# A change to a kernel

A Trainium2 kernel in raw Bass. Each change is traced through the code before it is run; then its result is given, and at the end why.

## The reference

~~~python
import numpy as np
import jax
import jax.numpy as jnp
def _softmax(x, axis=-1):
    return jax.nn.softmax(x, axis=axis)
def _gelu(x):
    return jax.nn.gelu(x, approximate=True)
def _silu(x):
    return jax.nn.silu(x)
def _sigmoid(x):
    return jax.nn.sigmoid(x)
def _layernorm(x, axis=-1, eps=1e-05):
    m = jnp.mean(x, axis=axis, keepdims=True)
    v = jnp.var(x, axis=axis, keepdims=True)
    return (x - m) / jnp.sqrt(v + eps)
def _scatter_add(tgt, idx, src, axis=0):
    return tgt.at[idx].add(src)
def _segment_sum(src, seg, n):
    return jax.ops.segment_sum(src, seg, n)
kernel_name = 'mk_adj_resnorm_d1_adj_r2_7fc5fe'
def setup_inputs(seed: int=0):
    np.random.seed(seed)
    _w = jnp.asarray
    def _rec_inputs():
        import jax
        import jax.numpy as jnp
        _gk = jax.random.key(seed)
        x = -9.806e-05 + 1 * jax.random.normal(jax.random.fold_in(_gk, 1), (8192, 64), jnp.float32)
        _a = jax.random.bernoulli(jax.random.fold_in(_gk, 2), 0.000244141, (8192, 8192))
        _a = jnp.logical_or(_a, jnp.swapaxes(_a, -1, -2))
        _a = jnp.logical_or(_a, jnp.eye(8192, dtype=bool))
        adj = _a.astype(jnp.int32)
        return (x, adj)
    x, adj = _rec_inputs()
    def _L0_gnn_setup():
        import jax, jax.numpy as jnp
        import numpy as np
        N = 4096
        F_IN = 64
        F_OUT = 64
        NEG_SLOPE = 0.01
        MASK_FILL = -1000000000000.0
        key = jax.random.key(seed)
        k1, k2, k3, k4 = jax.random.split(key, 4)
        x = jax.random.normal(k1, (N, F_IN), dtype=jnp.float32)
        adj_matrix = jax.random.randint(k2, (N, N), 0, 2, dtype=jnp.int32)
        W = jax.random.normal(k3, (F_IN, F_OUT), dtype=jnp.float32) * (1.0 / np.sqrt(F_IN))
        a = jax.random.normal(k4, (2 * F_IN, 1), dtype=jnp.float32) * (1.0 / np.sqrt(2 * F_IN))
        return {'x': x, 'adj_matrix': adj_matrix, 'W': W, 'a': a}
    _L0_gnn_all = _L0_gnn_setup()
    _L0_gnn_in = {k: v for k, v in _L0_gnn_all.items() if k in ('W', 'a')}
    del _L0_gnn_all
    return {'x': x, 'adj': adj, 'L0_gnn_W': _L0_gnn_in['W'], 'L0_gnn_a': _L0_gnn_in['a']}
def reference(x, adj, L0_gnn_W, L0_gnn_a):
    import jax
    import jax.numpy as jnp
    def _L0_gnn_ref(x, adj_matrix, W, a):
        import jax, jax.numpy as jnp
        import numpy as np
        N = 4096
        F_IN = 64
        F_OUT = 64
        NEG_SLOPE = 0.01
        MASK_FILL = -1000000000000.0
        h = x @ W
        a1 = a[:F_OUT, 0]
        a2 = a[F_OUT:, 0]
        f1 = h @ a1
        f2 = h @ a2
        e = jax.nn.leaky_relu(f1[:, None] + f2[None, :], NEG_SLOPE)
        e = jnp.where(adj_matrix > 0, e, MASK_FILL)
        attention = jax.nn.softmax(e, axis=1)
        h_prime = attention @ h
        return jax.nn.elu(h_prime)
    x = _layernorm(x + _L0_gnn_ref(x, adj, L0_gnn_W, L0_gnn_a), axis=-1)
    return x
_drawn_inputs = setup_inputs
def setup_inputs(seed=0):
    import zlib
    import numpy as np
    out = dict(_drawn_inputs(seed))
    spreads = {}
    factors = {}
    for name, (base, spread) in spreads.items():
        noise = np.random.default_rng([zlib.crc32(name.encode()), seed]).standard_normal(out[name].shape)
        drawn = base * np.exp(spread * noise) if base else spread * noise
        out[name] = jnp.asarray(drawn.astype(out[name].dtype))
    for name, factor in factors.items():
        out[name] = (out[name] * factor).astype(out[name].dtype)
    return out
~~~

## The kernel

This version passes the check below. Parts that the changes do not touch are left out, as marked.

~~~python
from contextlib import ExitStack
import numpy as np
import concourse.bass as bass
from concourse import mybir
P = 128
ALU = mybir.AluOpType
ACT = mybir.ActivationFunctionType
AX_X = mybir.AxisListType.X
F32, F16, BF16, I32, U32 = mybir.dt.float32, mybir.dt.float16, mybir.dt.bfloat16, mybir.dt.int32, mybir.dt.uint32
RMAX, RADD = bass.bass_isa.ReduceOp.max, bass.bass_isa.ReduceOp.add
SLOPE = 0.01
EPS = 1e-5
ROWS = 1024
T = ROWS // P
COLS = 1024
B = COLS // P
HALF = T // 2
SCALE = 128.0
BY = {"dve": (0, 4), "act": (1, 5, 6), "pool": (2, 3, 7)}
def gat_layer(nc, x, adj, W, a, out):
    N, F = x.shape
    S = N // ROWS
    NB = N // P
    CH = N // COLS
    PAIRS = CH // 2
    F1 = F + 1
    GC = 2 * F1
    PER_BANK = 512 // GC
    SPANS = [(k, min(k + PER_BANK, T)) for k in range(0, T, PER_BANK)]
    AB = len(SPANS)
    STEPS = 2 * B
# ... lines 32 to 35 left out
    TINY = 2.0 ** -100
    LIMITS = (6.0, 448.0 ** 2, NB * F / 64.0, 2.0 ** 98)
    with ExitStack() as ctx:
        def sb(name, shape, dt):
            return ctx.enter_context(nc.sbuf_tensor(name, shape, dt))
        def sem(name):
            return ctx.enter_context(nc.semaphore(name))
        acc = ctx.enter_context(nc.psum_tensor("acc", [P, 2 * AB, 512], F32))
        turned = ctx.enter_context(nc.psum_tensor("turned", [P, 2, ROWS], BF16))
        ring = sb("ring", [P, 4, HALF, COLS], I32)
        marks = sb("marks", [P, 2, T, COLS], BF16)
        signs = sb("signs", [P, 4, ROWS], BF16)
        edges = sb("edges", [P, 2, 4, ROWS], BF16)
        f1row = sb("f1row", [P, 2, ROWS], F32)
        f1col = sb("f1col", [P, T], F32)
# ... lines 51 to 53 left out
        f2tiny = sb("f2tiny", [P, NB], F32)
# ... lines 55 to 62 left out
        bounds = sb("bounds", [P, 4], F32)
        beyond = sb("beyond", [P, 2], F32)
        flag = sb("flag", [P, 1], I32)
        fmax = sb("fmax", [P, 3], F32)
        hcol = sb("hcol", [P, F1], F32)
        hsum = sb("hsum", [P, 1, F1], F32)
        sums = sb("sums", [P, 2, T, F1], F32)
        xin = sb("xin", [P, T, F], F32)
        dev = sb("dev", [P, T, F], F32)
        tiny = sb("tiny", [P, 6, T, 1], F32)
        pos, neg = edges[:, 0], edges[:, 1]
# ... lines 74 to 81 left out
        alone, recip, mean, var, rstd, work = (tiny[:, i] for i in range(6))
# ... lines 83 to 87 left out
        product_made = sem("product_made")
# ... lines 89 to 91 left out
        parts_ready = {kind: sem(f"parts_ready{kind}") for kind in range(2)}
        f1col_ready, f1row_made, f1row_taken = sem("f1col_ready"), sem("f1row_made"), sem("f1row_taken")
        f2tiny_ready, squares_ready = sem("f2tiny_ready"), sem("squares_ready")
        hcol_ready, hsum_ready = sem("hcol_ready"), sem("hsum_ready")
        turned_done, signs_made = sem("turned_done"), sem("signs_made")
        edges_made, main_done = sem("edges_made"), sem("main_done")
        acc_taken, agg_ready, recip_ready = sem("acc_taken"), sem("agg_ready"), sem("recip_ready")
        xin_loaded, below_ready, exp_ready = sem("xin_loaded"), sem("below_ready"), sem("exp_ready")
        y_ready, var_ready, seed_ready = sem("y_ready"), sem("var_ready"), sem("seed_ready")
        out_ready, dev_free = sem("out_ready"), sem("dev_free")
        last_below, last_exp, last_out = sem("last_below"), sem("last_exp"), sem("last_out")
        bound_ready, bounds_ready, flag_ready = sem("bound_ready"), sem("bounds_ready"), sem("flag_ready")
# ... lines 104 to 111 left out
        var_chain, high_taken = sem("var_chain"), sem("high_taken")
        passed = {nc.sync: sem("passed_sync"), nc.scalar: sem("passed_scalar"), nc.vector: sem("passed_vector"),
                  nc.gpsimd: sem("passed_gpsimd"), nc.tensor: sem("passed_tensor")}
        def flat(rows):
            return rows[:].rearrange("p (g e) f -> p g (e f)", e=HALF)
        def hold(eng, signal, value):
            eng.wait_ge(signal, value).then_inc(passed[eng], 1)
        def at(kind, k):
            return acc[:, AB * kind + k // PER_BANK, GC * (k % PER_BANK):GC * (k % PER_BANK + 1)]
        products = [("wt", 0), ("wa", 0)] + [("xt", g) for g in range(NB // 8)] \
            + [("h", g) for g in range(4)] + [("f1", g) for g in range(4)] + [("h", g) for g in range(4, NB // 4)]
        number = {p: n for n, p in enumerate(products)}
        BANKS = 2 * AB
        def taken(eng, n):
            eng.wait_ge(product_taken["act" if n % 2 else "dve"], n // 2 + 1)
        def take_products(eng, engine, copy):
            for n, (what, g) in enumerate(products):
                if ("act" if n % 2 else "dve") != engine:
                    continue
                bank = acc[:, n % BANKS]
                eng.wait_ge(product_made, n + 1)
                if what == "wt":
                    copy(wt2[:, 0], bank[0:F, 0:F])
                    last = copy(wt2[:, 1], bank[0:F, 0:F])
                elif what == "wa":
                    for r in range(2):
                        rows = slice(F * r, F * r + F)
                        last = copy(wblk[rows, r, F:F + 2], bank[rows, 0:2])
                elif what == "xt":
                    last = copy(xT[:, 4 * P * g:4 * P * (g + 1)], bank)
                elif what == "h":
                    rows = bank[:, 0:4 * (F + 2)].rearrange("p (t f) -> p t f", f=F + 2)
                    copy(h[:, 4 * g:4 * g + 4, 0:F], rows[:, :, 0:F])
                    last = copy(f12[:, 4 * g:4 * g + 4, :], rows[:, :, F:F + 2])
                else:
                    last = copy(f1row[:, g // 2, 512 * (g % 2):512 * (g % 2 + 1)], bank)
                last.then_inc(product_taken[engine], 1)
                yield what, g
        def edges_marked(eng, chunks, tiles=0):
            for name, ks in BY.items():
                count = chunks * len(ks) + sum(k < tiles for k in ks)
                if not (isinstance(count, int) and count == 0):
                    hold(eng, marked[name], count)
        def may_mark(eng, s, c, k):
            hold(eng, adj_loaded[2 * (c % 2) + k // HALF], (s * CH + c - c % 2) * 8 + 16)
            if not (isinstance(s, int) and s == 0 and c < 2):
                hold(eng, turned_done, (s * CH + c - 1) * B)
        def tile_of(c, k):
            return ring[:, 2 * (c % 2) + k // HALF, k % HALF], marks[:, c % 2, k]
        def columns(b):
            first = P * HALF * (b // HALF) + b % HALF
            return slice(first, first + HALF * (P - 1) + 1, HALF)
        def over_supers(eng, one):
            one(0, True, False)
            with eng.Fori(1, S - 1) as s:
                one(s, False, False)
            one(S - 1, False, True)
        def weigh(e, link, kind, c):
            blocks = slice(B * c, B * c + B)
            w = q[:, kind, blocks].rearrange("p (t o) -> p t o", o=1).to_broadcast([P, B, F1])
            high, low = parts[:, blocks, kind, 0:F1], parts[:, blocks, kind, F1:GC]
            link(e.tensor_tensor(wide[:, kind], h[:, blocks], w, ALU.mult))
            link(e.tensor_copy(high, wide[:, kind]))
            return e.tensor_tensor(low, wide[:, kind], high, ALU.subtract)
        def aggregate(e, link, s):
            for kind in range(2):
                last = e.tensor_tensor(sums[:, kind], sums[:, kind],
                                       ab[:, kind, bass.ds(s * T, T)].to_broadcast([P, T, F1]), ALU.mult)
            link(last)
            link(e.tensor_tensor(sums[:, 0], sums[:, 0], sums[:, 1], ALU.add))
            link(e.tensor_scalar(alone, sums[:, 0, :, F:F1], 0.0, None, ALU.is_le))
            link(e.tensor_tensor(sums[:, 1], hsum[:].to_broadcast([P, T, F1]), alone.to_broadcast([P, T, F1]), ALU.mult))
            return e.tensor_tensor(sums[:, 0], sums[:, 0], sums[:, 1], ALU.add)
        def average(e, link):
            link(e.tensor_tensor(num, num, recip.to_broadcast([P, T, F]), ALU.mult))
            return e.tensor_scalar(below, num, 0.0, None, ALU.min)
        def above(e, link):
            link(e.tensor_scalar(num, num, 0.0, -1.0, ALU.max, ALU.add))
            link(e.tensor_tensor(xin[:], xin[:], num, ALU.add))
        def spread(link):
            link(nc.vector.tensor_reduce(mean, xin[:], AX_X, ALU.add))
            link(nc.vector.tensor_scalar(mean, mean, -1.0 / F, None, ALU.mult))
            link(nc.vector.tensor_tensor(dev[:], xin[:], mean.to_broadcast([P, T, F]), ALU.add))
            link(nc.vector.tensor_tensor(below, dev[:], dev[:], ALU.mult))
            link(nc.vector.tensor_reduce(var, below, AX_X, ALU.add))
            return seed(link, var, rstd)
        def seed(link, v, r):
            link(nc.vector.tensor_scalar(v, v, 1.0 / F, EPS, ALU.mult, ALU.add))
            link(nc.vector.tensor_scalar(r.bitcast(I32), v.bitcast(I32), 1, None, ALU.logical_shift_right))
            return nc.vector.tensor_scalar(r.bitcast(I32), r.bitcast(I32), -1.0, float(0x5F3759DF), ALU.mult, ALU.add)
        def newton(e, link, v, r, t):
            for _ in range(3):
                link(e.tensor_tensor(t, r, r, ALU.mult))
                link(e.tensor_tensor(t, t, v, ALU.mult))
                link(e.tensor_scalar(t, t, -0.5, 1.5, ALU.mult, ALU.add))
                link(e.tensor_tensor(r, r, t, ALU.mult))
        def normed(e):
            return e.tensor_tensor(dev[:], dev[:], rstd.to_broadcast([P, T, F]), ALU.mult)
# ... lines 210 to 216 left out
        num, below = sums[:, 0, :, 0:F], sums[:, 1, :, 0:F]
        def where_needed(eng, general):
            eng.wait_ge(flag_ready, 1)
            with eng.If(eng.value_load(flag[0:1, 0:1], min_val=0, max_val=1) > 0):
                general()
        block = ctx.enter_context(nc.Block())
        @block.sync
        def _(sp):
            def load(s, c):
                for half in range(2):
                    edges_marked(sp, s * CH + c - 2, (half + 1) * HALF)
                    src = adj_halves[bass.ds(s, 1), c, half].rearrange("s p e w -> p (s e) w")
                    sp.dma_start(ring[:, 2 * (c % 2) + half], src).then_inc(adj_loaded[2 * (c % 2) + half], 16)
            def rows_in(s):
                if not (isinstance(s, int) and s == 0):
                    hold(sp, out_ready, s)
                sp.dma_start(flat(xin), x_rows[bass.ds(s, 1)].rearrange("s p g w -> p (s g) w")).then_inc(xin_loaded, 16)
            sp.dma_start(w_in[0:F, :], W).then_inc(w_loaded, 16)
            sp.dma_start(w_in[F:2 * F, :], W).then_inc(w_loaded, 16)
# ... lines 236 to 242 left out
            def one(s, first, last):
                for c in range(CH):
                    if not first or c > 1:
                        load(s, c)
                    if c == 1 and not first:
                        rows_in(s - 1)
            over_supers(sp, one)
            rows_in(S - 1)
            sp.wait_ge(last_out, 1)
            sp.dma_start(out_rows[S - 1], flat(dev)).then_inc(dev_free, 16)
            sp.wait_ge(dev_free, 16 * (S + 1))
            def general():
                rows_of = [v.rearrange("(g p e) c -> g p e c", p=P, e=HALF) for v in (adj, x, out)]
                with sp.Fori(0, NB // HALF) as g:
                    with sp.Fori(0, HALF) as e:
                        t = g * HALF + e
                        adj_rows, x_rows, out_rows = (
                            v[bass.ds(g, 1), :, bass.ds(e, 1)].rearrange("g p e c -> p (g e c)") for v in rows_of)
                        sp.dma_start(g_adj, adj_rows).then_inc(g_adj_loaded, 16)
                        sp.dma_start(g_x, x_rows).then_inc(g_x_loaded, 16)
                        hold(sp, g_out_ready, t + 1)
                        sp.dma_start(out_rows, g_dev).then_inc(g_stored, 16)
                        hold(sp, g_stored, t * 16 + 16)
            where_needed(sp, general)
        @block.gpsimd
        def _(pool):
            nc.gpsimd.memset(ident[:], 0.0).then_inc(pool_own, 1)
            pool.wait_ge(pool_own, 1)
            nc.gpsimd.affine_select(out=ident[:], in_=ident[:], compare_op=ALU.not_equal, fill=1.0, base=0,
                                    pattern=[[-1, P]], channel_multiplier=1).then_inc(pool_own, 1)
            pool.wait_ge(pool_own, 2)
            nc.gpsimd.tensor_copy(ident16[:], ident[:])
            nc.gpsimd.memset(wblk[:], 0.0)
            nc.gpsimd.memset(ones[:], 1.0)
            nc.gpsimd.memset(zeros[:].bitcast(F32), 0.0)
            nc.gpsimd.memset(h[:, :, F:F1], 1.0).then_inc(consts_ready, 1)
            def mark(s, c, tiles=BY["pool"]):
                for k in tiles:
                    may_mark(pool, s, c, k)
                    src, dst = tile_of(c, k)
                    nc.gpsimd.tensor_scalar(dst, src, 0, None, ALU.is_le).then_inc(marked["pool"], 1)
            def static_link(ins):
                own[0] += 1
                ins.then_inc(pool_own, 1)
                pool.wait_ge(pool_own, own[0])
            own = [2]
            mark(0, 0)
            mark(0, 1, BY["pool"][:2])
            pool.wait_ge(stat_ready, 1)
            nc.gpsimd.partition_all_reduce(fmax[:, 0:1], stat[:], P, RMAX).then_inc(fmax_ready, 1)
            pool.wait_ge(q_scaled, 1)
            pool.wait_ge(product_made, len(products))
            weigh(nc.gpsimd, static_link, 1, 0).then_inc(parts_ready[1], 1)
            mark(0, 1, BY["pool"][2:])
            LINKS = 4 + 1 + 2 + 12
            def one(s, first, last):
                count = [0]
                def link(ins):
                    count[0] += 1
                    ins.then_inc(pool_own, 1)
                    hold(pool, pool_own, (s - 1) * LINKS + (own[0] + count[0]))
                for c in range(CH):
                    if first and c + 1 < CH:
                        pool.wait_ge(parts_ready[1], c + 1)
                        weigh(nc.gpsimd, static_link, 1, c + 1).then_inc(parts_ready[1], 1)
                    if not (last and c == CH - 1) and not (first and c == 0):
                        mark(s + (c + 1) // CH, (c + 1) % CH)
                    if first and c == 5:
                        pool.wait_ge(hcol_ready, 1)
                        nc.gpsimd.partition_all_reduce(hsum[:, 0], hcol[:], P, RADD).then_inc(hsum_ready, 1)
                    if first:
                        continue
                    if c == 0:
                        hold(pool, acc_taken, s * BANKS)
                        pool.wait_ge(ab_ready, 1)
                        pool.wait_ge(hsum_ready, 1)
                        aggregate(nc.gpsimd, link, s - 1).then_inc(agg_ready, 1)
                    if c == 2:
                        hold(pool, recip_ready, s)
                        average(nc.gpsimd, link).then_inc(below_ready, 1)
                        hold(pool, xin_loaded, s * 16)
                        above(nc.gpsimd, link)
                    if c == 4:
                        hold(pool, exp_ready, s)
                        nc.gpsimd.tensor_tensor(xin[:], xin[:], below, ALU.add).then_inc(y_ready, 1)
                    if c == 5:
                        hold(pool, seed_ready, s)
                        newton(nc.gpsimd, link, var, rstd, work)
                        normed(nc.gpsimd).then_inc(out_ready, 1)
                assert first or count[0] == LINKS
            over_supers(pool, one)
            pool.wait_ge(bound_ready, 2)
            nc.gpsimd.partition_all_reduce(bounds[:], bound[:], P, RMAX).then_inc(bounds_ready, 1)
        @block.scalar
        def _(act):
            def copy(dst, src):
                return nc.scalar.copy(dst, src)
# ... lines 340 to 345 left out
            def mark(s, c, k):
                may_mark(act, s, c, k)
                src, dst = tile_of(c, k)
                nc.scalar.activation(dst, src, ACT.Relu, bias=ones[:, 0:1], scale=-1.0).then_inc(marked["act"], 1)
            early = {("h", 1): (0, 1), ("h", 5): (0, 5), ("h", 7): (0, 6), ("h", 11): (1, 1)}
            for product in take_products(act, "act", copy):
# ... lines 352 to 354 left out
            nc.scalar.activation(q[:, 0], f12[:, :, 1], ACT.Exp, bias=fmax[:, 1:2])
            nc.scalar.activation(q[:, 1], f12[:, :, 1], ACT.Exp, bias=fmax[:, 2:3], scale=SLOPE).then_inc(q_ready, 1)
            act.wait_ge(z_ready, 1)
            nc.scalar.activation(ab[:, :, :, 0], z[:], ACT.Exp).then_inc(ab_ready, 1)
# ... lines 359 to 362 left out
                taken(act, number["f1", g])
            def sign(s, jb):
                n = s * NB + jb
                if not (isinstance(s, int) and s == 0 and jb < 4):
                    hold(act, edges_made, n * 2 - 6)
                row = f1row[:, bass.ds(s % 2, 1)].rearrange("p s w -> p (s w)")
                nc.scalar.activation(signs[:, jb % 4], row, ACT.Relu, bias=f2tiny[:, jb:jb + 1], scale=TINY) \
                    .then_inc(signs_made, 1)
            def next_f1(s):
                nc.scalar.copy(f1col[:], f12[:, bass.ds((s + 2) % S * T, T), 0:1].rearrange("p t o -> p (t o)")) \
                    .then_inc(f1col_ready, 1)
            def take_f1(s):
                for b in range(2):
                    hold(act, f1row_made, (s - 1) * 2 + b + 1)
                    nc.scalar.copy(f1row[:, bass.ds((s + 1) % 2, 1), 512 * b:512 * (b + 1)].rearrange("p s w -> p (s w)"),
                                   acc[:, b]).then_inc(f1row_taken, 1)
            def exp_below(s):
                act.wait_ge(below_ready, s + 1)
                nc.scalar.activation(below, below, ACT.Exp).then_inc(exp_ready, 1)
            def rows_out(s):
                hold(act, out_ready, s + 1)
                act.dma_start(out_rows[bass.ds(s, 1)].rearrange("s p g w -> p (s g) w"), flat(dev)).then_inc(dev_free, 16)
            ACT_AT = [1, 3, 5, 7][:len(BY["act"])]
            def one(s, first, last):
                for c in range(CH):
                    if first:
                        if c:
                            act.wait_ge(squares_ready, c)
                        nc.scalar.activation(dev[:], h[:, B * c:B * c + B, 0:F], ACT.Square,
                                             accum_out=squares[:, c:c + 1]).then_inc(squares_ready, 1)
                    if c == 5 and not last:
                        next_f1(s)
                    for i in range(B):
                        sign(s, c * B + i)
                        if i == 3 and c == 0 and not first:
                            take_f1(s)
                        if i in ACT_AT and not (last and c == CH - 1) and not (first and c == 0):
                            mark(s + (c + 1) // CH, (c + 1) % CH, BY["act"][ACT_AT.index(i)])
                    if c == CH - 1 and first:
                        act.wait_ge(squares_ready, CH).then_inc(dev_free, 16)
                    if c == 3 and not first:
                        exp_below(s - 1)
                    if c == 6 and not first:
                        rows_out(s - 1)
            over_supers(act, one)
            act.wait_ge(last_below, 1)
            nc.scalar.activation(below, below, ACT.Exp).then_inc(last_exp, 1)
            def general():
                act.wait_ge(g_row_taken, NB // 4)
                with act.Fori(0, NB) as t:
                    hold(act, g_adj_loaded, t * 16 + 16)
                    nc.scalar.activation(g_scores, g_f2row, ACT.Identity, bias=f12[:, bass.ds(t, 1), 0:1]
                                         .rearrange("p t o -> p (t o)")).then_inc(g_scored, 1)
                    hold(act, g_masked, t + 1)
                    nc.scalar.activation(g_scores, g_scores, ACT.Exp, bias=g_max, accum_out=g_sum).then_inc(g_weighted, 1)
                    hold(act, g_below_ready, t + 1)
                    nc.scalar.activation(g_below, g_below, ACT.Exp).then_inc(g_exp_ready, 1)
            where_needed(act, general)
        @block.vector
        def _(dve):
            own = [0]
            def link(ins):
                own[0] += 1
                ins.then_inc(dve_own, 1)
                dve.wait_ge(dve_own, own[0])
            def copy(dst, src):
                return nc.vector.tensor_copy(dst, src)
            def mark(s, c, k):
                may_mark(dve, s, c, k)
                src, dst = tile_of(c, k)
                nc.vector.tensor_scalar(dst, src, 0, None, ALU.is_le).then_inc(marked["dve"], 1)
            early = {("h", 4): (0, 0), ("h", 8): (0, 4), ("h", 12): (1, 0)}
            for product in take_products(dve, "dve", copy):
                if product in early:
                    mark(0, *early[product])
                if product == ("h", NB // 4 - 2):
                    for g in (NB // 4 - 2, NB // 4 - 1):
                        taken(dve, number[("h", g)])
                    nc.vector.reduce_max(stat[:], f12[:, :, 1], AX_X).then_inc(stat_ready, 1)
                    nc.vector.tensor_scalar(f2tiny[:], f12[:, :, 1], TINY, None, ALU.mult).then_inc(f2tiny_ready, 1)
                    nc.vector.reduce_max(bound[:, 3:4], f12[:, :, 0], AX_X)
                    nc.vector.tensor_reduce(bound[:, 1:2], f12[:, :, 1], AX_X, ALU.min)
                    dve.wait_ge(stat_ready, 1)
                    link(nc.vector.tensor_copy(bound[:, 0:1], stat[:]))
                    nc.vector.tensor_scalar(bound[:, 1:2], bound[:, 1:2], -1.0, None, ALU.mult).then_inc(bound_ready, 1)
            dve.wait_ge(fmax_ready, 1)
            nc.vector.tensor_scalar(fmax[:, 1:2], fmax[:, 0:1], -1.0, None, ALU.mult)
            nc.vector.tensor_scalar(fmax[:, 2:3], fmax[:, 0:1], -SLOPE, None, ALU.mult).then_inc(shift_ready, 1)
            link(nc.vector.tensor_scalar(z[:, 0], f12[:, :, 0], fmax[:, 0:1], 1.0 - SLOPE, ALU.add, ALU.mult))
            link(nc.vector.tensor_scalar(z[:, 1], z[:, 0], -1.0, 0.0, ALU.mult, ALU.min))
            nc.vector.tensor_scalar(z[:, 0], z[:, 0], 0.0, None, ALU.min).then_inc(z_ready, 1)
            dve.wait_ge(q_ready, 1)
            nc.vector.tensor_scalar(q[:], q[:], SCALE, None, ALU.mult).then_inc(q_scaled, 1)
            dve.wait_ge(q_scaled, 1)
            dve.wait_ge(product_made, len(products))
            weigh(nc.vector, link, 0, 0).then_inc(parts_ready[0], 1)
            mark(0, 1, 4)
            def step(s, jb):
                n = s * NB + jb
                dve.wait_ge(turned_done, n + 1)
                dve.wait_ge(signs_made, n + 1)
                if not (isinstance(s, int) and s == 0 and jb < 4):
                    dve.wait_ge(main_done, n - 3)
                nc.vector.tensor_tensor(pos[:, jb % 4], signs[:, jb % 4], turned[:, jb % 2], ALU.is_gt) \
                    .then_inc(edges_made, 1)
                nc.vector.tensor_tensor(neg[:, jb % 4], signs[:, jb % 4], turned[:, jb % 2], ALU.is_equal) \
                    .then_inc(edges_made, 1)
            def take_sums(s):
                dve.wait_ge(main_done, s * NB + NB)
                banks = [(kind, b, k0, k1) for kind in range(2) for b, (k0, k1) in enumerate(SPANS)]
                for i in range(BANKS + 1):
                    if i < BANKS:
                        kind, b, k0, k1 = banks[i]
                        high = acc[:, i, 0:GC * (k1 - k0)].rearrange("p (k c) -> p k c", c=GC)[:, :, 0:F1]
                        copy(sums[:, kind, k0:k1], high).then_inc(high_taken, 1)
                    if i:
                        kind, b, k0, k1 = banks[i - 1]
                        low = acc[:, i - 1, 0:GC * (k1 - k0)].rearrange("p (k c) -> p k c", c=GC)[:, :, F1:GC]
                        dve.wait_ge(high_taken, s * BANKS + i)
                        nc.vector.tensor_tensor(sums[:, kind, k0:k1], sums[:, kind, k0:k1], low, ALU.add) \
                            .then_inc(acc_taken, 1)
            def reciprocal(s):
                dve.wait_ge(agg_ready, s + 1)
                nc.vector.reciprocal(recip, sums[:, 0, :, F:F1]).then_inc(recip_ready, 1)
            def linked(chain, value, ins):
                ins.then_inc(chain, 1)
                dve.wait_ge(chain, value)
            DVE_AT = [2, 5]
            def one(s, first, last):
                for c in range(CH):
                    if first and c + 1 < CH:
                        dve.wait_ge(parts_ready[0], c + 1)
                        weigh(nc.vector, link, 0, c + 1).then_inc(parts_ready[0], 1)
                    for i in range(B):
                        step(s, c * B + i)
                        if c == 0 and i == 1 and not first:
                            take_sums(s - 1)
                        if i in DVE_AT and not (last and c == CH - 1) and not (first and c == 0):
                            mark(s + (c + 1) // CH, (c + 1) % CH, BY["dve"][DVE_AT.index(i)])
                    if c == CH - 1 and first:
                        dve.wait_ge(squares_ready, CH)
                        nc.vector.reduce_sum(bound[:, 2:3], squares[:], AX_X).then_inc(bound_ready, 1)
                    if c == 4 and first:
                        nc.vector.tensor_reduce(hcol[:], h[:].rearrange("p t f -> p f t"), AX_X, ALU.add) \
                            .then_inc(hcol_ready, 1)
                    if c == 1 and not first:
                        reciprocal(s - 1)
                    if c == 4 and not first:
                        count = [0]
                        def in_loop(ins):
                            count[0] += 1
                            linked(var_chain, (s - 1) * 7 + count[0], ins)
                        dve.wait_ge(y_ready, s)
                        dve.wait_ge(dev_free, s * 16)
                        spread(in_loop).then_inc(seed_ready, 1)
                        assert count[0] == 7
            over_supers(dve, one)
            take_sums(S - 1)
            dve.wait_ge(acc_taken, S * BANKS)
            dve.wait_ge(hsum_ready, 1)
            dve.wait_ge(ab_ready, 1)
            link(aggregate(nc.vector, link, S - 1))
# ... lines 525 to 528 left out
            dve.wait_ge(last_exp, 1)
            link(nc.vector.tensor_tensor(xin[:], xin[:], below, ALU.add))
            dve.wait_ge(dev_free, S * 16)
            link(spread(link))
            newton(nc.vector, link, var, rstd, work)
            normed(nc.vector).then_inc(last_out, 1)
            dve.wait_ge(bounds_ready, 1)
            link(nc.vector.tensor_tensor(beyond[:, 0:1], bounds[:, 0:1], bounds[:, 1:2], ALU.add))
            link(nc.vector.tensor_scalar(beyond[:, 0:1], beyond[:, 0:1], LIMITS[0], None, ALU.is_le))
            link(nc.vector.tensor_scalar(beyond[:, 1:2], bounds[:, 2:3], LIMITS[1], None, ALU.is_le))
            link(nc.vector.tensor_tensor(beyond[:, 0:1], beyond[:, 0:1], beyond[:, 1:2], ALU.mult))
            link(nc.vector.tensor_scalar(beyond[:, 1:2], bounds[:, 2:3], LIMITS[2], None, ALU.is_ge))
            link(nc.vector.tensor_tensor(beyond[:, 0:1], beyond[:, 0:1], beyond[:, 1:2], ALU.mult))
            link(nc.vector.tensor_tensor(beyond[:, 1:2], bounds[:, 0:1], bounds[:, 3:4], ALU.max))
            link(nc.vector.tensor_scalar(beyond[:, 1:2], beyond[:, 1:2], LIMITS[3], None, ALU.is_le))
            link(nc.vector.tensor_tensor(beyond[:, 0:1], beyond[:, 0:1], beyond[:, 1:2], ALU.mult))
            nc.vector.tensor_scalar(flag[:], beyond[:, 0:1], 0.0, None, ALU.is_equal).then_inc(flag_ready, 1)
            def general():
                links = [0]
                def own(t, ins):
                    links[0] += 1
                    ins.then_inc(g_dve_own, 1)
                    dve.wait_ge(g_dve_own, t * OWN + links[0])
                for g in range(NB // 4):
                    dve.wait_ge(g_row_made, g + 1)
                    copy(g_f2row[:, 4 * P * g:4 * P * (g + 1)].rearrange("p (w e) -> p e w", e=HALF),
                         acc[:, g % 4].rearrange("p (e w) -> p e w", e=HALF)).then_inc(g_row_taken, 1)
                QUARTER = N // 4
                OWN = 3 * 4 + 11 + 3 + 12
                with dve.Fori(0, NB) as t:
                    dve.wait_ge(g_adj_loaded, t * 16 + 16)
                    dve.wait_ge(g_x_loaded, t * 16 + 16)
                    dve.wait_ge(g_scored, t + 1)
                    for i in range(4):
                        span = slice(QUARTER * i, QUARTER * (i + 1))
                        own(t, nc.vector.scalar_tensor_tensor(g_scores[:, span], g_scores[:, span], SLOPE,
                                                                      g_scores[:, span], ALU.mult, ALU.max))
                        nc.vector.scalar_tensor_tensor(g_scores[:, span], g_adj[:, span], 0.0, g_scores[:, span],
                                                       ALU.is_gt, ALU.mult)
                        own(t, nc.vector.tensor_scalar(g_mask, g_adj[:, span], 0.0, -1e12, ALU.is_le, ALU.mult))
                        own(t, nc.vector.tensor_tensor(g_scores[:, span], g_scores[:, span], g_mask, ALU.add))
                    own(t, nc.vector.reduce_max(g_max, g_scores, AX_X))
                    nc.vector.tensor_scalar(g_max, g_max, -1.0, None, ALU.mult).then_inc(g_masked, 1)
                    for g in range(NB // 4):
                        dve.wait_ge(g_turns, t * (NB // 4) + (g + 1))
                        copy(g_turned[:, g % 4], acc[:, g % 4]).then_inc(g_copied, 1)
                    dve.wait_ge(g_added, t + 1)
                    own(t, nc.vector.reciprocal(g_recip, g_sum))
                    own(t, nc.vector.tensor_scalar(g_h, acc[:, 5, 0:F], g_recip, None, ALU.mult))
                    nc.vector.tensor_scalar(g_below, g_h, 0.0, None, ALU.min).then_inc(g_below_ready, 1)
                    own(t, nc.vector.tensor_scalar(g_h, g_h, 0.0, -1.0, ALU.max, ALU.add))
                    own(t, nc.vector.tensor_tensor(g_h, g_h, g_x, ALU.add))
                    dve.wait_ge(g_exp_ready, t + 1)
                    own(t, nc.vector.tensor_tensor(g_h, g_h, g_below, ALU.add))
                    own(t, nc.vector.reduce_sum(g_mean, g_h, AX_X))
                    own(t, nc.vector.tensor_scalar(g_mean, g_mean, -1.0 / F, None, ALU.mult))
                    own(t, nc.vector.tensor_scalar(g_dev, g_h, g_mean, None, ALU.add))
                    own(t, nc.vector.tensor_tensor(g_sq, g_dev, g_dev, ALU.mult))
                    own(t, nc.vector.reduce_sum(g_var, g_sq, AX_X))
                    own(t, seed(lambda ins: own(t, ins), g_var, g_rstd))
                    newton(nc.vector, lambda ins: own(t, ins), g_var, g_rstd, g_mean)
                    nc.vector.tensor_scalar(g_dev, g_dev, g_rstd, None, ALU.mult).then_inc(g_out_ready, 1)
                assert links[0] == OWN
            where_needed(dve, general)
        @block.tensor
        def _(pe):
            def spread_f1(b, col):
                for i in range(4):
                    last = nc.tensor.matmul(acc[:, b, P * i:P * i + P], col[:, i:i + 1].to_broadcast([P, P]), ident[:],
                                            start=True, stop=True)
                return last
# ... lines 600 to 631 left out
            def turn(slot, b, place):
                for k in range(T):
                    last = nc.tensor.transpose(turned[:, place, P * k:P * k + P], marks[:, slot, k, columns(b)],
                                               ident16[:])
                last.then_inc(turned_done, 1)
            def zero(b):
                nc.tensor.matmul(acc[:, b].rearrange("p (o c) -> p o c", c=P), zeros[:],
                                 zeros[:].rearrange("p (o c) -> p o c", o=1).to_broadcast([P, 4, P]), start=True, stop=True)
# ... lines 640 to 678 left out
            def general():
                for g in range(NB // 4):
                    if g >= 4:
                        pe.wait_ge(g_row_taken, g - 3)
                    for i in range(4):
                        last = nc.tensor.matmul(acc[:, g % 4, P * i:P * i + P],
                                                f12[:, 4 * g + i, 1:2].to_broadcast([P, P]), ident[:], start=True, stop=True)
                    last.then_inc(g_row_made, 1)
                pe.wait_ge(g_row_taken, NB // 4)
                def turn_weights(g):
                    for i in range(4):
                        last = nc.tensor.transpose(acc[:, g % 4, P * i:P * i + P],
                                                   g_scores[:, columns(4 * g + i)], ident[:])
                    last.then_inc(g_turns, 1)
                with pe.Fori(0, NB) as t:
                    pe.wait_ge(g_weighted, t + 1)
                    turn_weights(0)
                    for g in range(NB // 4):
                        if g + 1 < NB // 4:
                            turn_weights(g + 1)
                        pe.wait_ge(g_copied, t * (NB // 4) + (g + 1))
                        for i in range(4):
                            last = nc.tensor.matmul(acc[:, 5, 0:F], g_turned[:, g % 4, P * i:P * i + P],
                                                    h[:, 4 * g + i, 0:F], start=(g == 0 and i == 0),
                                                    stop=(g == NB // 4 - 1 and i == 3))
                    last.then_inc(g_added, 1)
            where_needed(pe, general)
_INS = ["x", "adj", "L0_gnn_W", "L0_gnn_a"]
def kernel(**inputs):
# ... lines 708 to 713 left out
    for name in _INS:
        arr = _np.ascontiguousarray(inputs[name])
        arrays[f"in_{name}_dram"] = arr
        args.append(nc.dram_tensor(f"in_{name}_dram", arr.shape, _mybir.dt.from_np(arr.dtype), kind="ExternalInput").ap())
    out = nc.dram_tensor("out_0_dram", inputs["x"].shape, _mybir.dt.float32, kind="ExternalOutput").ap()
# ... lines 719 to 721 left out
~~~

## The check

Each version is built for the chip and then run in the instruction-level simulator with its race detector on. The run must end, and the outputs must be finite and agree with the reference within bounds. A version can fail by a data race, a semaphore race, a deadlock, NaN or inf, wrong values, a read of memory that it has not written, or a refusal by the build. The simulator fills memory that was never written with NaN and refuses most reads of bytes that still belong to an earlier tile.

## Change 1, to the kernel above

~~~diff
--- before.py
+++ after.py
@@ -44,7 +44,7 @@
         turned = ctx.enter_context(nc.psum_tensor("turned", [P, 2, ROWS], BF16))
         ring = sb("ring", [P, 4, HALF, COLS], I32)
         marks = sb("marks", [P, 2, T, COLS], BF16)
-        signs = sb("signs", [P, 4, ROWS], BF16)
+        signs = sb("signs", [P, 8, ROWS], BF16)
         edges = sb("edges", [P, 2, 4, ROWS], BF16)
         f1row = sb("f1row", [P, 2, ROWS], F32)
         f1col = sb("f1col", [P, T], F32)
@@ -64,7 +64,7 @@
         beyond = sb("beyond", [P, 2], F32)
         flag = sb("flag", [P, 1], I32)
         fmax = sb("fmax", [P, 3], F32)
-        hcol = sb("hcol", [P, F1], F32)
+        hcol = sb("hcol", [P, 5, F1], F32)
         hsum = sb("hsum", [P, 1, F1], F32)
         sums = sb("sums", [P, 2, T, F1], F32)
         xin = sb("xin", [P, T, F], F32)
@@ -119,7 +119,7 @@
         def at(kind, k):
             return acc[:, AB * kind + k // PER_BANK, GC * (k % PER_BANK):GC * (k % PER_BANK + 1)]
         products = [("wt", 0), ("wa", 0)] + [("xt", g) for g in range(NB // 8)] \
-            + [("h", g) for g in range(4)] + [("f1", g) for g in range(4)] + [("h", g) for g in range(4, NB // 4)]
+            + [("h", g) for g in range(NB // 4)] + [("f1", g) for g in range(4)]
         number = {p: n for n, p in enumerate(products)}
         BANKS = 2 * AB
         def taken(eng, n):
@@ -189,12 +189,13 @@
             link(e.tensor_scalar(num, num, 0.0, -1.0, ALU.max, ALU.add))
             link(e.tensor_tensor(xin[:], xin[:], num, ALU.add))
         def spread(link):
-            link(nc.vector.tensor_reduce(mean, xin[:], AX_X, ALU.add))
-            link(nc.vector.tensor_scalar(mean, mean, -1.0 / F, None, ALU.mult))
-            link(nc.vector.tensor_tensor(dev[:], xin[:], mean.to_broadcast([P, T, F]), ALU.add))
-            link(nc.vector.tensor_tensor(below, dev[:], dev[:], ALU.mult))
-            link(nc.vector.tensor_reduce(var, below, AX_X, ALU.add))
-            return seed(link, var, rstd)
+            def minus_mean():
+                link(nc.vector.tensor_reduce(mean, xin[:], AX_X, ALU.add))
+                return nc.vector.tensor_scalar(mean, mean, -1.0 / F, None, ALU.mult)
+            return [minus_mean, lambda: nc.vector.tensor_tensor(dev[:], xin[:], mean.to_broadcast([P, T, F]), ALU.add),
+                    lambda: nc.vector.tensor_tensor(below, dev[:], dev[:], ALU.mult),
+                    lambda: nc.vector.tensor_reduce(var, below, AX_X, ALU.add),
+                    lambda: seed(link, var, rstd)]
         def seed(link, v, r):
             link(nc.vector.tensor_scalar(v, v, 1.0 / F, EPS, ALU.mult, ALU.add))
             link(nc.vector.tensor_scalar(r.bitcast(I32), v.bitcast(I32), 1, None, ALU.logical_shift_right))
@@ -291,8 +292,6 @@
             pool.wait_ge(stat_ready, 1)
             nc.gpsimd.partition_all_reduce(fmax[:, 0:1], stat[:], P, RMAX).then_inc(fmax_ready, 1)
             pool.wait_ge(q_scaled, 1)
-            pool.wait_ge(product_made, len(products))
-            weigh(nc.gpsimd, static_link, 1, 0).then_inc(parts_ready[1], 1)
             mark(0, 1, BY["pool"][2:])
             LINKS = 4 + 1 + 2 + 12
             def one(s, first, last):
@@ -308,8 +307,8 @@
                     if not (last and c == CH - 1) and not (first and c == 0):
                         mark(s + (c + 1) // CH, (c + 1) % CH)
                     if first and c == 5:
-                        pool.wait_ge(hcol_ready, 1)
-                        nc.gpsimd.partition_all_reduce(hsum[:, 0], hcol[:], P, RADD).then_inc(hsum_ready, 1)
+                        pool.wait_ge(hcol_ready, 5)
+                        nc.gpsimd.partition_all_reduce(hsum[:, 0], hcol[:, 4], P, RADD).then_inc(hsum_ready, 1)
                     if first:
                         continue
                     if c == 0:
@@ -363,10 +362,10 @@
                 taken(act, number["f1", g])
             def sign(s, jb):
                 n = s * NB + jb
-                if not (isinstance(s, int) and s == 0 and jb < 4):
-                    hold(act, edges_made, n * 2 - 6)
+                if not (isinstance(s, int) and s == 0 and jb < 8):
+                    hold(act, edges_made, n * 2 - 14)
                 row = f1row[:, bass.ds(s % 2, 1)].rearrange("p s w -> p (s w)")
-                nc.scalar.activation(signs[:, jb % 4], row, ACT.Relu, bias=f2tiny[:, jb:jb + 1], scale=TINY) \
+                nc.scalar.activation(signs[:, jb % 8], row, ACT.Relu, bias=f2tiny[:, jb:jb + 1], scale=TINY) \
                     .then_inc(signs_made, 1)
             def next_f1(s):
                 nc.scalar.copy(f1col[:], f12[:, bass.ds((s + 2) % S * T, T), 0:1].rearrange("p t o -> p (t o)")) \
@@ -431,10 +430,17 @@
                 may_mark(dve, s, c, k)
                 src, dst = tile_of(c, k)
                 nc.vector.tensor_scalar(dst, src, 0, None, ALU.is_le).then_inc(marked["dve"], 1)
+            def quarter(i):
+                for g in (4 * i + 1, 4 * i + 3):
+                    taken(dve, number["h", g])
+                nc.vector.tensor_reduce(hcol[:, i], h[:, NB // 4 * i:NB // 4 * (i + 1)].rearrange("p t f -> p f t"), AX_X,
+                                        ALU.add).then_inc(hcol_ready, 1)
             early = {("h", 4): (0, 0), ("h", 8): (0, 4), ("h", 12): (1, 0)}
             for product in take_products(dve, "dve", copy):
                 if product in early:
                     mark(0, *early[product])
+                if product in (("h", 6), ("h", 10)):
+                    quarter(product[1] // 4 - 1)
                 if product == ("h", NB // 4 - 2):
                     for g in (NB // 4 - 2, NB // 4 - 1):
                         taken(dve, number[("h", g)])
@@ -445,17 +451,20 @@
                     dve.wait_ge(stat_ready, 1)
                     link(nc.vector.tensor_copy(bound[:, 0:1], stat[:]))
                     nc.vector.tensor_scalar(bound[:, 1:2], bound[:, 1:2], -1.0, None, ALU.mult).then_inc(bound_ready, 1)
+            quarter(2)
             dve.wait_ge(fmax_ready, 1)
             nc.vector.tensor_scalar(fmax[:, 1:2], fmax[:, 0:1], -1.0, None, ALU.mult)
             nc.vector.tensor_scalar(fmax[:, 2:3], fmax[:, 0:1], -SLOPE, None, ALU.mult).then_inc(shift_ready, 1)
             link(nc.vector.tensor_scalar(z[:, 0], f12[:, :, 0], fmax[:, 0:1], 1.0 - SLOPE, ALU.add, ALU.mult))
             link(nc.vector.tensor_scalar(z[:, 1], z[:, 0], -1.0, 0.0, ALU.mult, ALU.min))
             nc.vector.tensor_scalar(z[:, 0], z[:, 0], 0.0, None, ALU.min).then_inc(z_ready, 1)
+            quarter(3)
             dve.wait_ge(q_ready, 1)
             nc.vector.tensor_scalar(q[:], q[:], SCALE, None, ALU.mult).then_inc(q_scaled, 1)
             dve.wait_ge(q_scaled, 1)
             dve.wait_ge(product_made, len(products))
-            weigh(nc.vector, link, 0, 0).then_inc(parts_ready[0], 1)
+            for kind in range(2):
+                weigh(nc.vector, link, kind, 0).then_inc(parts_ready[kind], 1)
             mark(0, 1, 4)
             def step(s, jb):
                 n = s * NB + jb
@@ -463,9 +472,9 @@
                 dve.wait_ge(signs_made, n + 1)
                 if not (isinstance(s, int) and s == 0 and jb < 4):
                     dve.wait_ge(main_done, n - 3)
-                nc.vector.tensor_tensor(pos[:, jb % 4], signs[:, jb % 4], turned[:, jb % 2], ALU.is_gt) \
+                nc.vector.tensor_tensor(pos[:, jb % 4], signs[:, jb % 8], turned[:, jb % 2], ALU.is_gt) \
                     .then_inc(edges_made, 1)
-                nc.vector.tensor_tensor(neg[:, jb % 4], signs[:, jb % 4], turned[:, jb % 2], ALU.is_equal) \
+                nc.vector.tensor_tensor(neg[:, jb % 4], signs[:, jb % 8], turned[:, jb % 2], ALU.is_equal) \
                     .then_inc(edges_made, 1)
             def take_sums(s):
                 dve.wait_ge(main_done, s * NB + NB)
@@ -493,8 +502,25 @@
                     if first and c + 1 < CH:
                         dve.wait_ge(parts_ready[0], c + 1)
                         weigh(nc.vector, link, 0, c + 1).then_inc(parts_ready[0], 1)
+                    if c == 4 and not first:
+                        count = [0]
+                        def in_loop(ins):
+                            count[0] += 1
+                            linked(var_chain, (s - 1) * 7 + count[0], ins)
+                        dve.wait_ge(y_ready, s)
+                        dve.wait_ge(dev_free, s * 16)
+                        pieces = spread(in_loop)
                     for i in range(B):
                         step(s, c * B + i)
+                        if c == 4 and not first and i < len(pieces):
+                            if i:
+                                dve.wait_ge(var_chain, (s - 1) * 7 + count[0])
+                            if i + 1 < len(pieces):
+                                count[0] += 1
+                                pieces[i]().then_inc(var_chain, 1)
+                            else:
+                                pieces[i]().then_inc(seed_ready, 1)
+                                assert count[0] == 7
                         if c == 0 and i == 1 and not first:
                             take_sums(s - 1)
                         if i in DVE_AT and not (last and c == CH - 1) and not (first and c == 0):
@@ -503,20 +529,23 @@
                         dve.wait_ge(squares_ready, CH)
                         nc.vector.reduce_sum(bound[:, 2:3], squares[:], AX_X).then_inc(bound_ready, 1)
                     if c == 4 and first:
-                        nc.vector.tensor_reduce(hcol[:], h[:].rearrange("p t f -> p f t"), AX_X, ALU.add) \
+                        dve.wait_ge(hcol_ready, 4)
+                        nc.vector.tensor_reduce(hcol[:, 4], hcol[:, 0:4].rearrange("p t f -> p f t"), AX_X, ALU.add) \
                             .then_inc(hcol_ready, 1)
                     if c == 1 and not first:
                         reciprocal(s - 1)
-                    if c == 4 and not first:
-                        count = [0]
-                        def in_loop(ins):
-                            count[0] += 1
-                            linked(var_chain, (s - 1) * 7 + count[0], ins)
-                        dve.wait_ge(y_ready, s)
-                        dve.wait_ge(dev_free, s * 16)
-                        spread(in_loop).then_inc(seed_ready, 1)
-                        assert count[0] == 7
             over_supers(dve, one)
+            dve.wait_ge(bounds_ready, 1)
+            link(nc.vector.tensor_tensor(beyond[:, 0:1], bounds[:, 0:1], bounds[:, 1:2], ALU.add))
+            link(nc.vector.tensor_scalar(beyond[:, 0:1], beyond[:, 0:1], LIMITS[0], None, ALU.is_le))
+            link(nc.vector.tensor_scalar(beyond[:, 1:2], bounds[:, 2:3], LIMITS[1], None, ALU.is_le))
+            link(nc.vector.tensor_tensor(beyond[:, 0:1], beyond[:, 0:1], beyond[:, 1:2], ALU.mult))
+            link(nc.vector.tensor_scalar(beyond[:, 1:2], bounds[:, 2:3], LIMITS[2], None, ALU.is_ge))
+            link(nc.vector.tensor_tensor(beyond[:, 0:1], beyond[:, 0:1], beyond[:, 1:2], ALU.mult))
+            link(nc.vector.tensor_tensor(beyond[:, 1:2], bounds[:, 0:1], bounds[:, 3:4], ALU.max))
+            link(nc.vector.tensor_scalar(beyond[:, 1:2], beyond[:, 1:2], LIMITS[3], None, ALU.is_le))
+            link(nc.vector.tensor_tensor(beyond[:, 0:1], beyond[:, 0:1], beyond[:, 1:2], ALU.mult))
+            nc.vector.tensor_scalar(flag[:], beyond[:, 0:1], 0.0, None, ALU.is_equal).then_inc(flag_ready, 1)
             take_sums(S - 1)
             dve.wait_ge(acc_taken, S * BANKS)
             dve.wait_ge(hsum_ready, 1)
@@ -529,20 +558,10 @@
             dve.wait_ge(last_exp, 1)
             link(nc.vector.tensor_tensor(xin[:], xin[:], below, ALU.add))
             dve.wait_ge(dev_free, S * 16)
-            link(spread(link))
+            for piece in spread(link):
+                link(piece())
             newton(nc.vector, link, var, rstd, work)
             normed(nc.vector).then_inc(last_out, 1)
-            dve.wait_ge(bounds_ready, 1)
-            link(nc.vector.tensor_tensor(beyond[:, 0:1], bounds[:, 0:1], bounds[:, 1:2], ALU.add))
-            link(nc.vector.tensor_scalar(beyond[:, 0:1], beyond[:, 0:1], LIMITS[0], None, ALU.is_le))
-            link(nc.vector.tensor_scalar(beyond[:, 1:2], bounds[:, 2:3], LIMITS[1], None, ALU.is_le))
-            link(nc.vector.tensor_tensor(beyond[:, 0:1], beyond[:, 0:1], beyond[:, 1:2], ALU.mult))
-            link(nc.vector.tensor_scalar(beyond[:, 1:2], bounds[:, 2:3], LIMITS[2], None, ALU.is_ge))
-            link(nc.vector.tensor_tensor(beyond[:, 0:1], beyond[:, 0:1], beyond[:, 1:2], ALU.mult))
-            link(nc.vector.tensor_tensor(beyond[:, 1:2], bounds[:, 0:1], bounds[:, 3:4], ALU.max))
-            link(nc.vector.tensor_scalar(beyond[:, 1:2], beyond[:, 1:2], LIMITS[3], None, ALU.is_le))
-            link(nc.vector.tensor_tensor(beyond[:, 0:1], beyond[:, 0:1], beyond[:, 1:2], ALU.mult))
-            nc.vector.tensor_scalar(flag[:], beyond[:, 0:1], 0.0, None, ALU.is_equal).then_inc(flag_ready, 1)
             def general():
                 links = [0]
                 def own(t, ins):
~~~

### Trace

1. Hunks in order.
   - `signs` goes from 4 to 8 slots.
   - `hcol` becomes `[P, 5, F1]`.
   - `products` puts all 16 "h" before the four "f1".
   - `spread` now returns five callables.
   - Pool loses `weigh(..., 1, 0)` and its wait on `product_made`.
   - Pool waits `hcol_ready` 5 and reduces `hcol[:, 4]`.
   - `sign` uses slot `jb % 8` and threshold `n * 2 - 14`.
   - DVE gains `quarter(i)`, called at h6, at h10, after the loop, and after `z`.
   - DVE weighs both kinds of chunk 0.
   - `step` reads `jb % 8`.
   - The statistics of super s-1 are spread through the steps of c == 4, using `var_chain`, `y_ready`, `dev_free` and `seed_ready`.
   - `hcol[:, 4]` is reduced from the four partial sums.
   - The `beyond`/`flag` chain moves before `take_sums(S - 1)`.
   - The tail calls each piece under `link`.

2. Constants: S = 8, NB = 64, CH = 8, T = 8, B = 8, F1 = 65, GC = 130, PER_BANK = 3, AB = 3, BANKS = 6. `signs` grows from 8192 to 16384 bytes per partition and `hcol` from 260 to 1300. Several allocations are left out, so the SBUF total cannot be formed.

3. `signs` ring: does `n * 2 - 14` protect the slot? Slot `n % 8` was last read by step n-8. The two comparisons of that step bring `edges_made` to 2(n-8)+2 = 2n-14. For n = 8 that is 2, for n = 64 it is 114, and for n = 511 it is 1008. DVE reads the same `jb % 8`, and NB is a multiple of 8, so slots agree across supers. Closed by `hold(act, edges_made, n * 2 - 14)`.

4. Product order. "h" g is number 10+g and "f1" g is 26+g. Before, h0..h3 were 10..13, f1 was 14..17 and h4 was 18. Parity is unchanged: even g goes to DVE, odd g to Activation. At h14 DVE waits for h15, taken by Activation. Number 25 uses bank 1, last used by number 19, which is h9 and also Activation's. No cycle shows in the printed lines. The PE's product loop is left out (partly left out: kernel, pair).

5. Chunk 0, kind 1 moves to DVE. Pool's first `weigh` in `one` waits `parts_ready[1]` at 1. DVE signals that from the last subtraction of `weigh(kind=1)`, after `dve.wait_ge(product_made, len(products))`. So the dropped Pool wait is carried transitively, and `wide[:, 1]` is free when Pool rewrites it. DVE's increment precedes Pool's first increment through the same wait. The Pool count `own[0]` is kept in Python and shrinks with its two removed links. Closed by `pool.wait_ge(parts_ready[1], c + 1)`.

6. `quarter(0)` at h6 reads h tiles 0..15. Are their writers awaited? `taken` is called for h1 and h3, both numbers odd (11 and 13), so Activation's only. DVE's own h0 and h2 have no explicit wait. The h6 product is number 16; if the left-out PE loop waits for its bank's previous copy, that covers number 10 (h0), not number 12 (h2). Between the h2 write and the read stand the h4 and h6 copies on the same engine. The Trainium skill's Vector page says DRAIN does not make a same-engine read-after-write safe, yet its measured stale case is for consecutive ops, and one intervening DVE op removed it. Thus the bytes would be right on silicon. Whether the race detector accepts queue order across several instructions is not settled by the printed lines. `quarter(1)` has the same shape with h6. `quarter(2)` and `quarter(3)` come after `taken` for h14 and h15, so they are covered. This stays a possible data race.

7. `hcol`: four quarters raise `hcol_ready` to 4. At c == 4 of super 0, DVE waits 4, writes `hcol[:, 4]` from `hcol[:, 0:4]` viewed as p f t, and raises it to 5. Pool waits 5 at c == 5. Source and destination do not overlap. Closed.

8. Statistics in the loop, first trip s = 1, c = 4. `count = [0]`, and `pieces` holds five callables. Nothing has run yet, since `spread` only builds the list. DVE waits `y_ready` 1 and `dev_free` 16, the latter given by Activation in super 0.
   Step i = 0 issues its comparisons. Then `i + 1 < len(pieces)` holds, so `count[0] += 1` runs first and the count is 1.
   Next `pieces[0]()` calls `minus_mean`, whose first line is `link(nc.vector.tensor_reduce(mean, ...))`. Here `link` is `in_loop`: `count[0] += 1` makes 2, and `linked(var_chain, (s - 1) * 7 + count[0], ins)` attaches one increment and waits for 2.

9. Who brings `var_chain` to 2? Super 0 skips this branch through `not first`, so the semaphore is 0 on entry. The reduction makes it 1. The second increment is the `.then_inc(var_chain, 1)` on the `tensor_scalar` returned by `minus_mean`, which DVE issues only after the wait. Other printed increments of `var_chain` are none; the left-out lines of the DVE body stand after `over_supers`, behind this wait in the same queue. So DVE waits for an increment that lies behind it.

10. Do the totals hide this? The count goes 2 after i = 0, 3, 4, 5 after i = 3, and 7 after the two links of `seed`; so `assert count[0] == 7` holds at build time. Waits for i = 1..4 would be 2, 3, 4, 5, matched by real increments, and the seed links would wait 6 and 7, matched as well. Only the inner wait of `minus_mean` is one too high: the outer increment was counted before the inner one. The middle trip s = 4 would need 23 with 22 present; it is never reached.

11. Consequence of the stuck wait: DVE stops after step jb = 32 of super 1. `edges_made` stalls, so Activation's `sign` stalls on its hold eight steps later. `seed_ready` never comes, so Pool stops at c == 5. Nothing else on DVE can proceed.

12. Remaining places. The moved `beyond` chain waits `bounds_ready`, which Pool raises after its own `over_supers` from `bound_ready` 2; DVE supplied both increments earlier, the second at c == 7 of super 0. Pool's last normalisation depends on `seed_ready` from inside the loop, so no new cycle arises. In the tail, `link(piece())` evaluates the inner link first and the outer one afterwards, and `link` counts at its own call, so those waits match.

13. Weighing. The missing own-engine wait in `quarter(0)` and `quarter(1)` lies earlier in the run but is only a possible race, with whole instructions in between. The wait for 2 on `var_chain` in the first looped super has just one increment ahead of it on every schedule. The forecast is a hang of the Vector queue at s = 1, c = 4, i = 0, with a data-race report at `quarter` as the lesser alternative.

Verdict before the run: it deadlocks (chance of passing: 2 in 100).

### Result

The version failed with a data race.

~~~text
RaceCondition: Single-core race (core 0)
READ(h) without proper synchronization with prior op WRITE(h) which is DVE instruction #9, but this READ is only synchronized with DVE instructions through #8.
Prior Instruction I-2211 : DVE TensorCopy wait:S[product_made]>=13 out=[dt.float32@h_set+520:[[4160, 128], [65, 4], [1, 64]]] in=[dt.float32@acc_set:[[3072, 128], [66, 4], [1, 64]]] 
Current Instruction I-2223 : DVE TensorReduce wait:S[product_taken_act]>=7 out=[dt.float32@hcol_set:[[325, 128], [1, 65]]] in=[dt.float32@h_set:[[4160, 128], [1, 65], [65, 16]]] op=AluOpType.add axis=AxisListType.X  update:S[hcol_ready]++1
~~~

## Trying a fix

Step 6: I-2211 is h2's copy (number 12, `product_made` 13, offset 520 = tile 8); I-2223 is `quarter(0)`, awaiting only `product_taken_act` 7. A wait on `product_taken_dve` 7 is missing. Step 9's inner `var_chain` wait also hangs: count the outer increment after `pieces[i]()`.

~~~diff
--- before.py
+++ after.py
@@ -432,5 +432,5 @@
                 nc.vector.tensor_scalar(dst, src, 0, None, ALU.is_le).then_inc(marked["dve"], 1)
             def quarter(i):
-                for g in (4 * i + 1, 4 * i + 3):
+                for g in (4 * i + 1, 4 * i + 2, 4 * i + 3):
                     taken(dve, number["h", g])
                 nc.vector.tensor_reduce(hcol[:, i], h[:, NB // 4 * i:NB // 4 * (i + 1)].rearrange("p t f -> p f t"), AX_X,
@@ -517,6 +517,6 @@
                                 dve.wait_ge(var_chain, (s - 1) * 7 + count[0])
                             if i + 1 < len(pieces):
+                                pieces[i]().then_inc(var_chain, 1)
                                 count[0] += 1
-                                pieces[i]().then_inc(var_chain, 1)
                             else:
                                 pieces[i]().then_inc(seed_ready, 1)
~~~

The added g = 4i + 2 makes DVE wait for its own latest copy in each quarter, at 7, 9, 11 and 13, all already issued, so nothing can stall there. The `var_chain` waits become 1, 2, 3, 4, 5, 6, 7, each matched by an earlier increment, and the assertion still finds 7. The main risk is the left-out PE and Activation lines, which may depend on the old product order. Chance of passing: 85 in 100.

The patched version passed the check.

The pass confirms that both faults are gone together; neither hunk was tested alone, and nothing was run on a chip. The added wait is a real order on DVE's own copies, and the reordered count lets the statistics run. No part of the change is taken back; for quarters 2 and 3 the added wait covers nothing that earlier waits did not.

To mend: `flag_ready` now precedes `take_sums(S - 1)`, and no printed wait keeps PE's `general` off `acc` until then. This matters only when the flag sends the engines into `general`; the pass does not show that the run went there, and part of PE's body is left out.

## Why change 1 failed

The rule is the checker's: queue order on Vector alone does not put a read after an earlier write, so the read's waits, directly or through another engine, or an explicit drain must cover its own engine's last write too. Before the change the `h` reduction stood at c == 4, after `taken` for h14, DVE's own last product.

On a chip, likely only the checker objects: the Vector page's measured staleness went away with one intervening DVE op, and several stand here.

The trace in hindsight. Step 6 found the right lines, but left them as "a possible data race", and step 13 ranked them below the hang although they come earlier. It left open whether the checker accepts queue order across several instructions. The printed kernel argues against that: before reading `f12` it runs `for g in (NB // 4 - 2, NB // 4 - 1)` with `taken`, and `link` also makes DVE wait on itself.

Steps 8 to 10 are sound by the code, but that hang was never run on its own, since the race came first. Unlike the race, it does not depend on the checker: a wait whose only remaining increment stands behind it in the same queue would stop a chip too.

Step 11 is off by one: after n = 96 `edges_made` is 194, which `sign` 104 meets (208 - 14). Number 105 is the first that its hold stops. Pool does stop at c == 5, but likely before its `seed_ready` hold: `mark` of chunk 6 comes first there and holds for `turned_done` 104, while `turned` has two places and step 96 is the last to free one.

Step 12 found no new cycle in the moved `beyond` chain, but did not ask what the earlier flag releases on the other engines.

To carry over. When a read is moved forward among its producers, check that its waits, or for its own engine an explicit drain, cover the last write of each engine to the bytes that it reads, its own engine included; for this checker queue order on Vector alone does not put a read after an earlier write.
